# A change to a kernel

A Trainium2 kernel in Tile for eight cores. Each change is traced through the code before it is run; then its result is given, and at the end why.

## The inputs

From the reference program:

~~~python
kernel_name = 'mk_adaln_d1_jaxref_r8_f36996'
_drawn_inputs = setup_float32
def setup_float32(seed: int=0):
    np.random.seed(seed)
    _w = jnp.asarray
    def _L0_attn_setup():
        import jax, jax.numpy as jnp
        import numpy as np
        NH = 16
        key = jax.random.key(0)
        ks = jax.random.split(key, 5)
        B, T, D = (2, 256, 256)
        scale = 0.02
        return {'x': jax.random.normal(ks[0], (B, T, D), dtype=jnp.float32), 'Wq': jax.random.normal(ks[1], (D, D), dtype=jnp.float32) * scale, 'Wk': jax.random.normal(ks[2], (D, D), dtype=jnp.float32) * scale, 'Wv': jax.random.normal(ks[3], (D, D), dtype=jnp.float32) * scale, 'Wo': jax.random.normal(ks[4], (D, D), dtype=jnp.float32) * scale}
    _L0_attn_in = _L0_attn_setup()
    def _L0_ffn_setup():
        import jax, jax.numpy as jnp
        import numpy as np
        TOP_K = 2
        key = jax.random.key(0)
        ks = jax.random.split(key, 5)
        B, S, D, F, E = (2, 128, 256, 512, 8)
        scale_in = 1.0 / np.sqrt(D)
        scale_f = 1.0 / np.sqrt(F)
        return {'hidden_states': jax.random.normal(ks[0], (B, S, D), dtype=jnp.float32), 'gate_w': jax.random.normal(ks[1], (D, E), dtype=jnp.float32) * scale_in, 'w1': jax.random.normal(ks[2], (E, D, F), dtype=jnp.float32) * scale_in, 'w3': jax.random.normal(ks[3], (E, D, F), dtype=jnp.float32) * scale_in, 'w2': jax.random.normal(ks[4], (E, F, D), dtype=jnp.float32) * scale_f}
    _L0_ffn_in = _L0_ffn_setup()
    _L0_c = _w((lambda *s: np.random.randn(*s).astype(np.float32) * 0.05)(4, 256))
    _L0_wmod = _w((lambda *s: np.random.randn(*s).astype(np.float32) * 0.05)(256, 6 * 256) * 256 ** (-0.5))
    _d = {'L0_attn_x': _L0_attn_in['x'], 'L0_attn_Wq': _L0_attn_in['Wq'], 'L0_attn_Wk': _L0_attn_in['Wk'], 'L0_attn_Wv': _L0_attn_in['Wv'], 'L0_attn_Wo': _L0_attn_in['Wo'], 'L0_ffn_gate_w': _L0_ffn_in['gate_w'], 'L0_ffn_w1': _L0_ffn_in['w1'], 'L0_ffn_w3': _L0_ffn_in['w3'], 'L0_ffn_w2': _L0_ffn_in['w2'], 'L0_c': _L0_c, 'L0_wmod': _L0_wmod}
    _x0 = _d['L0_attn_x']
    _d['L0_attn_x'] = jax.random.normal(jax.random.fold_in(jax.random.key(0), 1), (4, 512, 256), dtype=_x0.dtype)
    del _x0
    return _d
def setup_float32(seed=0):
    import zlib
    import numpy as np
    out = dict(_drawn_inputs(seed))
    spreads = {}
    factors = {'L0_attn_Wq': 8.0, 'L0_attn_Wk': 8.0, 'L0_attn_Wv': 8.0, 'L0_attn_Wo': 8.0}
    for name, (base, spread) in spreads.items():
        noise = np.random.default_rng([zlib.crc32(name.encode()), seed]).standard_normal(out[name].shape)
        drawn = base * np.exp(spread * noise) if base else spread * noise
        out[name] = jnp.asarray(drawn.astype(out[name].dtype))
    for name, factor in factors.items():
        out[name] = (out[name] * factor).astype(out[name].dtype)
    return out
def setup_inputs():
    return {k: jnp.asarray(v).astype(jnp.bfloat16) for k, v in setup_float32(0).items()}
~~~

## The kernel

This version passes the check below.

~~~python
import numpy as np
import ml_dtypes
import concourse.bass as bass
from concourse import mybir
F32 = mybir.dt.float32
BF16 = mybir.dt.bfloat16
ACT = mybir.ActivationFunctionType
ALU = mybir.AluOpType
AX = mybir.AxisListType
NE = 8
def input_shard_spec():
    return {
        "L0_attn_x": (("core_a", "core_b"), None, None),
        "L0_c": (("core_a", "core_b"), None),
    }
def kernel(tc, ins, outs):
    nc = tc.nc
    x, c = ins["L0_attn_x"], ins["L0_c"]
    wq, wk, wv, wo = (ins["L0_attn_W" + n] for n in "qkvo")
    gw, w1, w3, w2 = (ins["L0_ffn_" + n] for n in ("gate_w", "w1", "w3", "w2"))
    wmod = ins["L0_wmod"]
    out = outs[0]
    p = np.arange(128)
    k32 = np.arange(32)
    cb = np.zeros((128, 456), np.float32)
    cb[:, 0:128] = np.eye(128)
    cb[:, 128:136] = np.arange(8)[None, :]
    cb[:, 136:264] = (p[:, None] < p[None, :])
    cb[:, 264:328] = np.arange(1, 65)[None, :]
    cbt = nc.inline_tensor(cb.astype(ml_dtypes.bfloat16), name="const_bf")
    ce = np.zeros((32, 11, 128), np.float32)
    for g in range(4):
        ce[:, g, :] = (p[None, :] == 32 * g + k32[:, None])
        ce[g, 4, :] = (p // 32 == g)
        ce[g, 5, :] = np.where(p >= 32 * (g + 1), -30000.0, 0.0)
    ce[:, 6, 0:32] = np.where(k32[None, :] > k32[:, None], -30000.0, 0.0)
    ce[:, 6, 32:64] = np.where(k32[None, :] < k32[:, None], -30000.0, 0.0)
    for par in range(2):
        ce[par, 7 + par, :] = -1.0
        ce[par, 9 + par, :] = -1.0
        for g in range(1, 4):
            ce[2 + g, 9 + par, :] = (p // 32 == g)
    cet = nc.inline_tensor(np.tile(ce.reshape(32, 11 * 128), (4, 1)).astype(ml_dtypes.bfloat16), name="const_mask")
    cf = np.zeros((2, 128, 6), np.float32)
    even = ((p // 16) % 2 == 0).astype(np.float32)
    for h in range(2):
        cf[h, :, 0] = 0.25 * even
        cf[h, :, 1] = 0.25 * (1 - even)
        cf[h, :, 2] = h
        cf[h, :, 3] = 1 - h
        cf[h, :, 4] = -30000.0 * (1 - h)
        cf[h, :, 5] = -30000.0 * h
    cft = nc.inline_tensor(cf.reshape(256, 6), name="const_f")
    h = nc.sync.snap(nc.sync.partition_id() % 2)
    ha = nc.scalar.snap(nc.scalar.partition_id() % 2)
    with (
        tc.sbuf_pool(name="sb", bufs=1) as sb,
        tc.sbuf_pool(name="wk", bufs=3) as wkp,
        tc.psum_pool(name="psA", bufs=6) as psA,
        tc.psum_pool(name="psB", bufs=2) as psB,
    ):
        def pa(dt=F32, n=512):
            return psA.tile([128, n], dt, name="pa", tag="a")
        def pb(shape, dt=F32):
            return psB.tile(shape, dt, name="pb", tag="b")
        dz = sb.tile([128, 512], BF16, name="dz")
        nc.vector.memset(dz[:], 0.0)
        def keep_warm(n, cols=512):
            t = pb([128, 512])
            for _ in range(n):
                nc.tensor.matmul(t[:, 0:cols], lhsT=dz[:, 0:128], rhs=dz[:, 0:cols], start=True, stop=True)
        xb = sb.tile([128, 4, 256], BF16, name="xb")
        cbs = sb.tile([128, 456], BF16, name="cbs")
        ces = sb.tile([128, 11, 128], BF16, name="ces")
        cfs = sb.tile([128, 6], F32, name="cfs")
        wn = sb.tile([128, 4, 2, 256], BF16, name="wn")
        cT = sb.tile([128, 2], BF16, name="cT")
        wm = sb.tile([128, 2, 1536], BF16, name="wm")
        gws = sb.tile([128, 2, 8], BF16, name="gws")
        xr = x[0]
        wmr = wmod.rearrange("(k p) n -> p k n", p=128)
        nc.gpsimd.dma_start(out=cbs[:], in_=cbt[:, :])
        nc.sync.dma_start(out=xb[:, 0, :], in_=xr[bass.ds(h * 128, 128), :])
        nc.scalar.dma_start(out=xb[:, 1, :], in_=xr[bass.ds((1 - ha) * 128, 128), :])
        nc.sync.dma_start(out=xb[:, 2, :], in_=xr[bass.ds((3 - h) * 128, 128), :])
        nc.scalar.dma_start(out=xb[:, 3, :], in_=xr[bass.ds((2 - 2 * ha) * 128, 128), :])
        nc.sync.dma_start(out=wn[:, 1], in_=wk.rearrange("(k p) i -> p k i", p=128))
        nc.scalar.dma_start(out=cT[:], in_=c[0, :].rearrange("(k p) -> p k", p=128))
        nc.sync.dma_start(out=wn[:, 0], in_=wq.rearrange("(k p) i -> p k i", p=128))
        nc.scalar.dma_start(out=wm[:, :, 0:512], in_=wmr[:, :, 0:512])
        nc.sync.dma_start(out=cfs[:], in_=cft[bass.ds(h * 128, 128), :])
        nc.sync.dma_start(out=wn[:, 2], in_=wv.rearrange("(k p) i -> p k i", p=128))
        nc.sync.dma_start(out=ces[:].rearrange("p a b -> p (a b)"), in_=cet[:, :])
        nc.gpsimd.dma_start(out=gws[:], in_=gw.rearrange("(k p) e -> p k e", p=128))
        nc.sync.dma_start(out=wm[:, :, 512:1536], in_=wmr[:, :, 512:1536])
        nc.sync.dma_start(out=wn[:, 3], in_=wo.rearrange("(k p) i -> p k i", p=128))
        w1s, w3s, w2s = [], [], []
        for e in range(NE):
            a = sb.tile([128, 2, 512], BF16, name=f"w1_{e}")
            b = sb.tile([128, 2, 512], BF16, name=f"w3_{e}")
            d = sb.tile([128, 4, 256], BF16, name=f"w2_{e}")
            nc.sync.dma_start(out=a[:], in_=w1[e].rearrange("(k p) f -> p k f", p=128))
            nc.sync.dma_start(out=b[:], in_=w3[e].rearrange("(k p) f -> p k f", p=128))
            nc.sync.dma_start(out=d[:], in_=w2[e].rearrange("(k p) f -> p k f", p=128))
            w1s.append(a); w3s.append(b); w2s.append(d)
        ident = cbs[:, 0:128]
        iota8 = cbs[:, 128:136]
        before = cbs[:, 136:264]
        iota64 = cbs[:, 264:328]
        order = tc.manual_schedule(engines={mybir.EngineType.PE, mybir.EngineType.DVE, mybir.EngineType.Activation, mybir.EngineType.Pool})
        order.__enter__()
        keep_warm(11)
        warm = sb.tile([128, 1], F32, name="warm")
        nc.gpsimd.memset(warm[:], 0.0)
        nc.scalar.activation(warm[:], warm[:], ACT.Tanh)
        th = sb.tile([128, 2], F32, name="th")
        sc = sb.tile([128, 2], BF16, name="sc")
        mod = sb.tile([128, 12], F32, name="mod")
        def mod_cols(js):
            modp = pb([128, 12])
            for j in js:
                for k in range(2):
                    nc.tensor.matmul(modp[:, j:j + 1], lhsT=wm[:, k, j * 128:(j + 1) * 128],
                                     rhs=sc[:, k:k + 1], start=(k == 0), stop=(k == 1))
            return modp
        wT = sb.tile([128, 4, 2, 256], BF16, name="wT")
        def wtrans_pe(w, src):
            t = pb([128, 2, 256], BF16)
            for k in range(2):
                for oc in range(2):
                    nc.tensor.transpose(t[:, k, oc * 128:(oc + 1) * 128],
                                        src[:, oc, k * 128:(k + 1) * 128], ident)
            return t
        def wtrans(w, src):
            nc.scalar.copy(wT[:, w], wtrans_pe(w, src)[:])
        Va = sb.tile([128, 4, 16, 17], BF16, name="Va")
        mt = sb.tile([128, 2, 2, 4, 32], BF16, name="mt")
        nc.gpsimd.memset(mt[:], 0.0)
        for g in range(1, 4):
            nc.gpsimd.memset(mt[0:32 * g, :, :, :, 2 + g], -30000.0)
        nc.gpsimd.memset(Va[:], 1.0)
        st = sb.tile([128, 4, 6], F32, name="st")
        mv = sb.tile([128, 4, 2], F32, name="mv")
        rs = sb.tile([128, 4], F32, name="rs")
        mhalf = sb.tile([128, 4], F32, name="mhalf")
        nc.gpsimd.memset(mhalf[:], -0.5)
        xn = sb.tile([128, 4, 256], BF16, name="xn")
        hT = sb.tile([128, 2, 512], BF16, name="hT")
        def rstd(dst, var, n):
            t = wkp.tile([128, n], F32, name="rt", tag=f"rt{n}")
            nc.vector.tensor_scalar(t[:], var, 1e-5, None, ALU.add)
            nc.gpsimd.tensor_tensor(dst, t[:], mhalf[:, 0:n], ALU.pow)
        def stats(i):
            nc.vector.bn_stats(st[:, i, :], xb[:, i, :])
            nc.vector.bn_aggr(mv[:, i, :], st[:, i, :])
        stats(0)
        stats(1)
        stats(2)
        stats(3)
        rstd(rs[:], mv[:, :, 1], 4)
        wtrans(1, wn[:, 1])
        nc.scalar.activation(th[:], cT[:], ACT.Tanh, scale=0.5)
        nc.vector.tensor_scalar(th[:], th[:], 0.5, 0.5, ALU.mult, ALU.add)
        nc.vector.tensor_tensor(sc[:], th[:], cT[:], ALU.mult)
        keep_warm(1)
        wtrans(0, wn[:, 0])
        keep_warm(1)
        modp = mod_cols(range(4))
        nc.vector.tensor_copy(mod[:, 0:2], modp[:, 0:2])
        nc.vector.tensor_scalar(mod[:, 2:4], modp[:, 2:4], 1.0, None, ALU.add)
        keep_warm(2)
        nmr = sb.tile([128, 4], F32, name="nmr")
        nc.vector.scalar_tensor_tensor(nmr[:], mv[:, :, 0], -1.0, rs[:], ALU.mult, ALU.mult)
        tps = [pa(BF16, 512) for _ in range(2)]
        for i in range(4):
            if i % 2 == 0:
                nc.vector.tensor_scalar(xn[:, i, :], xb[:, i, :], mv[:, i, 0:1], rs[:, i:i + 1],
                                        ALU.subtract, ALU.mult)
            else:
                nc.scalar.activation(xn[:, i, :], xb[:, i, :], ACT.Identity, scale=rs[:, i:i + 1],
                                     bias=nmr[:, i:i + 1])
            for k in range(2):
                nc.tensor.transpose(tps[k][:, i * 128:(i + 1) * 128], xn[:, i, k * 128:(k + 1) * 128], ident)
        wtrans_v = wtrans_pe(2, wn[:, 2])
        nc.vector.tensor_scalar(hT[:, 0, :], tps[0][:], mod[:, 2:3], mod[:, 0:1], ALU.mult, ALU.add)
        nc.scalar.activation(hT[:, 1, :], tps[1][:], ACT.Identity, scale=mod[:, 3:4], bias=mod[:, 1:2])
        nc.scalar.copy(wT[:, 2], wtrans_v[:])
        hx = sb.tile([128, 2, 128], BF16, name="hx")
        nc.vector.tensor_scalar(hx[:], hT[:, :, 0:128], cfs[:, 2:3], None, ALU.mult)
        nc.vector.scalar_tensor_tensor(hx[:], hT[:, :, 256:384], cfs[:, 3:4], hx[:], ALU.mult, ALU.add)
        ih = sb.tile([128, 2, 128], BF16, name="ih")
        for i in range(2):
            nc.gpsimd.tensor_scalar(ih[:, i], ident, cfs[:, 2 + i:3 + i], None, ALU.mult)
        xc = sb.tile([128, 2, 256], BF16, name="xc")
        for i in range(2):
            nc.gpsimd.tensor_scalar(xc[:, i], xb[:, 2 * i, :], mv[:, 2 * i, 0:1], None, ALU.subtract)
        scb = sb.tile([128, 2, 128], BF16, name="scb")
        nc.gpsimd.tensor_copy(scb[:], sc[:].unsqueeze(2).to_broadcast([128, 2, 128]))
        KT = sb.tile([128, 2, 512], BF16, name="KT")
        Qm = sb.tile([128, 2, 2, 3, 128], BF16, name="Qm")
        Vx = sb.tile([128, 2, 272], BF16, name="Vx")
        mT = sb.tile([128, 2, 3, 128], BF16, name="mT")
        def qkproj(cc):
            kp = pa()
            qp = pa()[:, 0:256].rearrange("p (s t) -> p s t", s=2)
            for k in range(2):
                nc.tensor.matmul(qp, lhsT=wT[:, 0, k, cc * 128:(cc + 1) * 128],
                                 rhs=hT[:, k, :].rearrange("p (a b t) -> p a b t", a=2, b=2)[:, :, 0],
                                 start=(k == 0), stop=(k == 1))
            nc.vector.tensor_scalar(Qm[:, 0, cc, 0:2, :], qp, cfs[:, 0:1], None, ALU.mult)
            nc.scalar.activation(Qm[:, 1, cc, 0:2, :], qp, ACT.Copy, scale=cfs[:, 1:2])
            for k in range(2):
                nc.tensor.matmul(kp[:], lhsT=wT[:, 1, k, cc * 128:(cc + 1) * 128], rhs=hT[:, k, :],
                                 start=(k == 0), stop=(k == 1))
            nc.scalar.copy(KT[:, cc], kp[:])
        def qxproj():
            qx = pb([128, 2, 128])
            for cc in range(2):
                for k in range(2):
                    nc.tensor.matmul(qx[:, cc], lhsT=wT[:, 0, k, cc * 128:(cc + 1) * 128], rhs=hx[:, k, :],
                                     start=(k == 0), stop=(k == 1), skip_group_check=True)
            nc.vector.tensor_scalar(Qm[:, 0, :, 2, :], qx[:], cfs[:, 0:1], None, ALU.mult)
            nc.scalar.activation(Qm[:, 1, :, 2, :], qx[:], ACT.Copy, scale=cfs[:, 1:2])
        def vproj():
            for b2 in range(2):
                vp = pa().rearrange("p (b o) -> p b o", b=2)
                for i in range(2):
                    for k in range(2):
                        t0 = (2 * b2 + i) * 128
                        nc.tensor.matmul(vp[:, i, :], lhsT=hT[:, k, t0:t0 + 128], rhs=wT[:, 2, k, :],
                                         start=(k == 0), stop=(k == 1), skip_group_check=True)
                nc.scalar.copy(Va[:, 2 * b2:2 * b2 + 2, :, 0:16], vp.rearrange("p b (h d) -> p b h d", h=16))
        def vxs():
            for sl in range(2):
                nc.gpsimd.tensor_scalar(Vx[:, sl, :], Va[:, 3].rearrange("p h d -> p (h d)"),
                                        cfs[:, 2 + sl:3 + sl], None, ALU.mult)
        def clamp(dst, src, shape, nm):
            m = sb.tile(shape, F32, name=nm + "m")
            s = sb.tile(shape, F32, name=nm + "s")
            g = sb.tile(shape, F32, name=nm + "g")
            nc.gpsimd.tensor_scalar(m[:], src, 0.25, None, ALU.max)
            nc.gpsimd.tensor_scalar(s[:], src, -0.25, None, ALU.min)
            nc.gpsimd.tensor_scalar(g[:], src, 0.0, None, ALU.is_ge)
            nc.gpsimd.tensor_tensor(m[:], m[:], s[:], ALU.subtract)
            nc.gpsimd.tensor_tensor(m[:], m[:], g[:], ALU.mult)
            nc.gpsimd.tensor_tensor(dst, m[:], s[:], ALU.add)
        ga = sb.tile([128, 2], F32, name="ga")
        gb = sb.tile([128, 256], F32, name="gb")
        wog = sb.tile([128, 2, 256], BF16, name="wog")
        sbb = sb.tile([128, 2, 128], BF16, name="sbb")
        ones = sb.tile([128, 128], BF16, name="ones")
        gwc = sb.tile([128, 2, 8], BF16, name="gwc")
        gk = sb.tile([128, 2, 8], F32, name="gk")
        def gate_consts():
            t = pb([128, 2, 8])
            for k in range(2):
                nc.tensor.matmul(t[:, 0], lhsT=ones[:], rhs=gwc[:, k], start=(k == 0), stop=(k == 1), skip_group_check=True)
            for k in range(2):
                nc.tensor.matmul(t[:, 1], lhsT=sbb[:, k], rhs=gws[:, k], start=(k == 0), stop=(k == 1), skip_group_check=True)
            nc.scalar.copy(gk[:], t[:])
        def mod_rest():
            modp2 = pb([128, 512])
            for j in range(4, 10):
                for k in range(2):
                    nc.tensor.matmul(modp2[:, j:j + 1], lhsT=wm[:, k, j * 128:(j + 1) * 128],
                                     rhs=sc[:, k:k + 1], start=(k == 0), stop=(k == 1), skip_group_check=True)
            for k in range(2):
                nc.tensor.matmul(modp2[:, 256:512], lhsT=scb[:, k, :], rhs=wm[:, k, 1280:1536],
                                 start=(k == 0), stop=(k == 1), skip_group_check=True)
            mr = sb.tile([128, 6], F32, name="mr")
            nc.scalar.copy(mr[:], modp2[:, 4:10])
            gbraw = sb.tile([128, 256], F32, name="gbraw")
            nc.scalar.copy(gbraw[:], modp2[:, 256:512])
            nc.gpsimd.tensor_copy(mod[:, 6:8], mr[:, 2:4])
            nc.gpsimd.tensor_scalar(mod[:, 8:10], mr[:, 4:6], 1.0, None, ALU.add)
            nc.gpsimd.memset(ones[:], 1.0)
            nc.gpsimd.tensor_copy(sbb[:], mr[:, 2:4].unsqueeze(2).to_broadcast([128, 2, 128]))
            for k in range(2):
                nc.gpsimd.tensor_scalar(gwc[:, k], gws[:, k], mod[:, 8 + k:9 + k], None, ALU.mult)
            clamp(ga[:], mr[:, 0:2], [128, 2], "ga")
            for oc in range(2):
                nc.gpsimd.tensor_scalar(wog[:, oc, :], wn[:, 3, oc, :], ga[:, oc:oc + 1], None, ALU.mult)
            clamp(gb[:], gbraw[:], [128, 256], "gb")
        mpa = sb.tile([128, 2, 4, 2], F32, name="mpa")
        mpd = sb.tile([128, 2, 4, 2, 2], F32, name="mpd")
        mpx = sb.tile([128, 2, 4, 2], F32, name="mpx")
        def kblk(r0, cc, kb, n=1):
            return KT[r0:r0 + 32, cc, kb * 128:(kb + n) * 128]
        def mmt(r0, o, l, r, st, sp):
            return lambda: nc.tensor.matmul(o, lhsT=l, rhs=r, start=st, stop=sp, tile_position=(r0, 0),
                                            skip_group_check=True)
        def p1(kind, cc, rp):
            mm = []
            rgs = (2 * rp, 2 * rp + 1)
            bk = {rg: pa() for rg in rgs}
            def score(rg, par, c0, c1, slot, kb, st, sp):
                r0 = 32 * rg
                mm.append(mmt(r0, bk[rg][:, c0:c1], Qm[r0:r0 + 32, par, cc, slot, :],
                              KT[r0:r0 + 32, cc, kb * 128:kb * 128 + c1 - c0], st, sp))
            if kind == "a":
                for par in range(2):
                    for rg in rgs:
                        score(rg, par, par * 256, par * 256 + 256, 1, 0, par == 0, True)
            elif kind == "x":
                for par in range(2):
                    for rg in rgs:
                        score(rg, par, par * 128, par * 128 + 128, 2, 3, par == 0, True)
            else:
                for rg in rgs:
                    r0 = 32 * rg
                    mm.append(mmt(r0, bk[rg][:].rearrange("p (c t) -> p c t", c=4), ces[r0:r0 + 32, 4, :],
                                  ces[r0:r0 + 32, 5, :].unsqueeze(1).to_broadcast([32, 4, 128]), True, False))
                for g in range(4):
                    for rg in rgs:
                        r0 = 32 * rg
                        o = bk[rg][:].rearrange("p (c t) -> p c t", c=4)[:, :, 32 * g:32 * g + 32]
                        mm.append(mmt(r0, o, ces[r0:r0 + 32, g, :],
                                      ces[r0:r0 + 32, 6, 0:32].unsqueeze(1).to_broadcast([32, 4, 32]), False, False))
                for sl in range(2):
                    for par in range(2):
                        for rg in rgs:
                            c0 = (sl * 2 + par) * 128
                            score(rg, par, c0, c0 + 128, sl, 2 * sl, False, True)
            def fin():
                for rg in rgs:
                    if kind == "a":
                        d, n, q = mpa[:, cc, rg], 512, 2
                    elif kind == "x":
                        d, n, q = mpx[:, cc, rg], 256, 2
                    else:
                        d, n, q = mpd[:, cc, rg].rearrange("p a b -> p (a b)"), 512, 4
                    nc.vector.tensor_reduce(d, bk[rg][:, 0:n].rearrange("p (q s) -> p q s", q=q), AX.X, ALU.max)
            return mm, fin
        Ps = {}
        def p2(kind, cc, rp):
            mm = []
            rgs = (2 * rp, 2 * rp + 1)
            bk = {rg: pa() for rg in rgs}
            nb = 1 if kind == "x" else 2
            for b2 in range(nb):
                for rg in rgs:
                    r0 = 32 * rg
                    kb, sl = {"a": (b2, 1), "x": (3, 2), "d": (2 * b2, b2)}[kind]
                    mm.append(mmt(r0, bk[rg][:, b2 * 256:b2 * 256 + 256], KT[r0:r0 + 32, cc, kb * 128:kb * 128 + 128],
                                  Qm[r0:r0 + 32, :, cc, sl, :], b2 == 0, False))
            if kind == "d":
                for g in range(4):
                    for rg in rgs:
                        r0 = 32 * rg
                        o = bk[rg][:].rearrange("p (c t) -> p c t", c=4)[:, :, 32 * g:32 * g + 32]
                        mm.append(mmt(r0, o, ces[r0:r0 + 32, g, :],
                                      ces[r0:r0 + 32, 6, 32:64].unsqueeze(1).to_broadcast([32, 4, 32]), False, False))
            for par in range(2):
                for rg in rgs:
                    r0 = 32 * rg
                    o = bk[rg][:, 0:nb * 256].rearrange("p (a b t) -> p a b t", a=nb, b=2)[:, :, par]
                    if kind == "d":
                        l, r = ces[r0:r0 + 32, 9 + par, :], mT[r0:r0 + 32, cc, 0:2, :]
                    elif kind == "a":
                        l, r = ces[r0:r0 + 32, 7 + par, :], mT[r0:r0 + 32, cc, 1, :].unsqueeze(1).to_broadcast([32, 2, 128])
                    else:
                        l, r = ces[r0:r0 + 32, 7 + par, :], mT[r0:r0 + 32, cc, 2:3, :]
                    mm.append(mmt(r0, o, l, r, False, True))
            def fin():
                for rg in rgs:
                    P = wkp.tile([128, nb * 256], BF16, name="P" + kind, tag="P" + kind, bufs=8)
                    nc.scalar.activation(P[:], bk[rg][:, 0:nb * 256], ACT.Exp)
                    Ps[kind, cc, rg] = P
            return mm, fin
        def run(*units):
            n = max(len(u[0]) for u in units)
            for i in range(n):
                for u in units:
                    for m in u[0][i * len(u[0]) // n:(i + 1) * len(u[0]) // n]:
                        m()
            for u in units:
                u[1]()
        def combine(cc, rp):
            g = slice(2 * rp, 2 * rp + 2)
            mm = wkp.tile([128, 2, 2], F32, name="mm", tag="mm")
            nc.vector.tensor_tensor(mm[:], mpd[:, cc, g, 1, :], mpa[:, cc, g], ALU.max)
            nc.vector.scalar_tensor_tensor(mt[:, cc, 0, g, 0:2], mpx[:, cc, g], cfs[:, 4:5], mpd[:, cc, g, 0, :],
                                           ALU.add, ALU.max)
            nc.vector.scalar_tensor_tensor(mt[:, cc, 1, g, 0:2], mpx[:, cc, g], cfs[:, 5:6], mm[:], ALU.add, ALU.max)
        def mtrans(cc, rp):
            t = pb([128, 3, 128])
            p0 = 64 * rp
            m = [mt[:, cc, sl, 2 * rp:2 * rp + 2].rearrange("p g x -> p (g x)") for sl in range(2)]
            for o, l, r, st_ in ((0, 0, ident, True), (1, 1, ident, False), (2, 0, ih[:, 0], False), (2, 1, ih[:, 1], False)):
                nc.tensor.matmul(t[p0:p0 + 64, o], lhsT=m[l], rhs=r, start=st_, stop=True, skip_group_check=True,
                                 tile_position=(0, p0))
            nc.scalar.copy(mT[p0:p0 + 64, cc], t[p0:p0 + 64])
        Os = {}
        def pv(cc, rp):
            if rp == 0:
                Os[cc] = pb([128, 272])
            first = rp == 0
            for kind, col, sl, V in (("a", 0, 1, Vf[0]), ("a", 1, 1, Vf[1]), ("d", 0, 0, Vf[0]), ("d", 1, 1, Vf[2]),
                                     ("x", 0, 0, Vx[:, 0, :]), ("x", 0, 1, Vx[:, 1, :])):
                for rg in (2 * rp, 2 * rp + 1):
                    for par in range(2):
                        hd = cc * 8 + rg * 2 + par
                        o = sl * 136 + (rg * 2 + par) * 17
                        n0 = (col * 2 + par) * 128
                        nc.tensor.matmul(Os[cc][:, o:o + 17], lhsT=Ps[kind, cc, rg][:, n0:n0 + 128],
                                         rhs=V[:, hd * 17:(hd + 1) * 17], start=first, stop=kind == "x",
                                         skip_group_check=True)
                        first = False
        zz = sb.tile([128, 2, 256], BF16, name="zz")
        def norm(cc):
            den = wkp.tile([128, 16], F32, name="den", tag="den")
            Ov = Os[cc][:].rearrange("p (s h d) -> p s h d", s=2, h=8)
            dv = den[:].rearrange("p (s h) -> p s h", s=2)
            nc.vector.reciprocal(dv, Ov[:, :, :, 16])
            for sl in range(2):
                nc.vector.tensor_tensor(zz[:, sl, cc * 128:(cc + 1) * 128].rearrange("p (h d) -> p h d", h=8),
                                        Ov[:, sl, :, 0:16], dv[:, sl].unsqueeze(2).to_broadcast([128, 8, 16]), ALU.mult)
        Vf = [Va[:, i].rearrange("p h d -> p (h d)") for i in range(4)]
        x2 = sb.tile([128, 2, 256], F32, name="x2")
        mine = sb.tile([128, 2, 256], BF16, name="mine")
        def chain(s):
            def t8(nm, dt=F32, n=8, sh=None):
                return wkp.tile(sh or [128, n], dt, name=nm, tag=nm)
            zT = wkp.tile([128, 2, 128], BF16, name="zT", tag="zT")
            t = pb([128, 2, 128], BF16)
            for k in range(2):
                nc.tensor.transpose(t[:, k, :], zz[:, s, k * 128:(k + 1) * 128], ident)
            if s == 0:
                nc.vector.tensor_copy(zT[:], t[:])
            else:
                nc.scalar.copy(zT[:], t[:])
            yield
            A = pa(n=256)
            B = pa().rearrange("p (k t) -> p k t", k=4)[:, 0:2]
            nc.tensor.matmul(A[:], lhsT=ident, rhs=xb[:, 2 * s, :], start=True, stop=False)
            for k in range(2):
                nc.tensor.matmul(A[:], lhsT=zT[:, k, :], rhs=wT[:, 3, k, :], start=False, stop=(k == 1))
            for d in range(2):
                nc.tensor.matmul(B[:, d], lhsT=xc[:, s, d * 128:(d + 1) * 128], rhs=ident, start=(d == 0), stop=False,
                                 skip_group_check=True)
                for k in range(2):
                    nc.tensor.matmul(B[:, d], lhsT=wT[:, 3, k, d * 128:(d + 1) * 128], rhs=zT[:, k, :], start=False,
                                     stop=(k == 1), skip_group_check=True)
            st2, mv2, rs2, nmean, nmr2 = t8("st2", n=6), t8("mv2", n=2), t8("rs2", n=1), t8("nmean", n=1), t8("nmr2", n=1)
            xn2 = wkp.tile([128, 256], BF16, name="xn2", tag="xn2")
            BT = wkp.tile([128, 2, 128], BF16, name="BT", tag="BT")
            nc.vector.bn_stats(st2[:], A[:])
            nc.vector.bn_aggr(mv2[:], st2[:])
            rstd(rs2[:], mv2[:, 1:2], 1)
            nc.vector.tensor_tensor(nmean[:], mv[:, 2 * s, 0:1], mv2[:, 0:1], ALU.subtract)
            nc.scalar.copy(BT[:], B)
            nc.scalar.copy(x2[:, s, :], A[:])
            yield
            lp = pb([128, 8])
            for k in range(2):
                nc.tensor.matmul(lp[:], lhsT=BT[:, k, :], rhs=gwc[:, k, :], start=(k == 0), stop=(k == 1))
            yield
            l0, lg, m8, i8f, nm = t8("l0"), t8("lg"), t8("m8"), t8("i8f"), t8("nm", n=1)
            ex, dn, sm = t8("ex"), t8("dn"), t8("sm", n=1)
            i8 = t8("i8", mybir.dt.uint32)
            oh = t8("oh", BF16, sh=[128, 2, 8])
            sel, posm, cmb = t8("sel", BF16), t8("posm", BF16), t8("cmb", BF16)
            G = wkp.tile([128, 8, 64], BF16, name="G", tag="G", bufs=2)
            GW = wkp.tile([128, 8, 64], BF16, name="GW", tag="GW", bufs=2)
            nc.vector.scalar_tensor_tensor(l0[:], gk[:, 0], nmean[:], lp[:], ALU.mult, ALU.add)
            nc.vector.scalar_tensor_tensor(lg[:], l0[:], rs2[:], gk[:, 1], ALU.mult, ALU.add)
            nc.vector.scalar_tensor_tensor(nmr2[:], mv2[:, 0:1], -1.0, rs2[:], ALU.mult, ALU.mult)
            nc.scalar.activation(xn2[:], A[:], ACT.Identity, scale=rs2[:], bias=nmr2[:])
            nc.vector.max(m8[:], lg[:])
            nc.vector.max_index(i8[:], m8[:], lg[:])
            nc.vector.tensor_copy(i8f[:], i8[:])
            nc.vector.tensor_tensor(oh[:], iota8.unsqueeze(1).to_broadcast([128, 2, 8]),
                                    i8f[:, 0:2].unsqueeze(2).to_broadcast([128, 2, 8]), ALU.is_equal)
            yield
            pp = pb([128, 8])
            for j in range(2):
                nc.tensor.matmul(pp[:], lhsT=before, rhs=oh[:, j], start=(j == 0), stop=(j == 1))
            nc.vector.tensor_tensor(sel[:], oh[:, 0], oh[:, 1], ALU.add)
            nc.vector.scalar_tensor_tensor(posm[:], pp[:], 1.0, sel[:], ALU.add, ALU.mult)
            for hf in range(2):
                nc.vector.tensor_tensor(G[:, 4 * hf:4 * hf + 4], iota64.unsqueeze(1).to_broadcast([128, 4, 64]),
                                        posm[:, 4 * hf:4 * hf + 4].unsqueeze(2).to_broadcast([128, 4, 64]), ALU.is_equal)
            yield
            X = wkp.tile([128, 2, 512], BF16, name="X", tag="X", bufs=2)
            Gf = G[:].rearrange("p e c -> p (e c)")
            GWf = GW[:].rearrange("p e c -> p (e c)")
            GT = wkp.tile([128, 4, 128], BF16, name="GT", tag="GT", bufs=2)
            xg = [pa() for _ in range(2)]
            for hf in range(2):
                c0, c1 = hf * 256, hf * 256 + 256
                for k in range(2):
                    nc.tensor.matmul(xg[hf][:, k * 256:k * 256 + 256], lhsT=xn2[:, k * 128:(k + 1) * 128], rhs=Gf[:, c0:c1],
                                     start=True, stop=True, skip_group_check=True)
                nc.vector.tensor_scalar(X[:, 0, c0:c1], xg[hf][:, 0:256], mod[:, 8:9], mod[:, 6:7], ALU.mult, ALU.add)
                nc.scalar.activation(X[:, 1, c0:c1], xg[hf][:, 256:512], ACT.Identity, scale=mod[:, 9:10], bias=mod[:, 7:8])
            XG[s] = (X, GT)
            yield
            nc.vector.tensor_scalar(nm[:], m8[:, 0:1], -0.5, None, ALU.mult)
            nc.scalar.activation(ex[:], m8[:], ACT.Tanh, bias=nm[:], scale=0.5)
            yield
            nc.vector.tensor_scalar(dn[:], ex[:], -1.0, 1.0, ALU.mult, ALU.add)
            nc.vector.reciprocal(dn[:], dn[:])
            nc.vector.scalar_tensor_tensor(ex[:], ex[:], 1.0, dn[:], ALU.add, ALU.mult)
            nc.vector.tensor_reduce(sm[:], ex[:], AX.X, ALU.add)
            yield
            nc.vector.reciprocal(sm[:], sm[:])
            nc.vector.tensor_scalar(ex[:, 0:2], ex[:, 0:2], sm[:], None, ALU.mult)
            nc.vector.tensor_scalar(cmb[:], oh[:, 0], ex[:, 0:1], None, ALU.mult)
            nc.vector.scalar_tensor_tensor(cmb[:], oh[:, 1], ex[:, 1:2], cmb[:], ALU.mult, ALU.add)
            nc.gpsimd.tensor_tensor(GW[:], G[:], cmb[:].unsqueeze(2).to_broadcast([128, 8, 64]), ALU.mult)
            yield
            gt = pb([128, 4, 128], BF16)
            for pr in range(4):
                nc.tensor.transpose(gt[:, pr], GWf[:, pr * 128:(pr + 1) * 128], ident)
            nc.scalar.copy(GT[:], gt[:])
        XG = {}
        def ffn(s):
            X, GT = XG[s]
            hids = []
            ys = []
            def down(pr):
                yp = pa(n=256)
                for f in range(4):
                    for i in range(2):
                        nc.tensor.matmul(yp[64 * i:64 * i + 64, :], lhsT=hids[pr][:, i, f, :],
                                         rhs=w2s[2 * pr + i][:, f, :], start=(f == 0), stop=(f == 3),
                                         tile_position=(0, 64 * i), skip_group_check=True)
                y = wkp.tile([128, 256], BF16, name="y", tag="y", bufs=8)
                nc.vector.tensor_tensor(y[:], yp[:], gb[:], ALU.mult)
                ys.append(y)
            def up(e):
                pr, i = divmod(e, 2)
                if i == 0:
                    hids.append(wkp.tile([128, 2, 4, 64], BF16, name="hid", tag="hid", bufs=8))
                hid = hids[pr]
                gu = pa().rearrange("p (w f c) -> p w f c", w=2, f=4)
                for w, ws in ((0, w1s[e]), (1, w3s[e])):
                    for f in range(4):
                        for k in range(2):
                            nc.tensor.matmul(gu[:, w, f], lhsT=ws[:, k, f * 128:(f + 1) * 128],
                                             rhs=X[:, k, e * 64:(e + 1) * 64], start=(k == 0), stop=(k == 1),
                                             skip_group_check=True)
                sg = wkp.tile([128, 4, 64], BF16, name="sg", tag="sg", bufs=8)
                nc.scalar.activation(sg[:], gu[:, 0], ACT.Silu)
                nc.vector.tensor_tensor(hid[:, i], gu[:, 1], sg[:], ALU.mult)
            def scatter():
                acc = pb([128, 256])
                for pr in range(4):
                    nc.tensor.matmul(acc[:], lhsT=GT[:, pr], rhs=ys[pr][:], start=(pr == 0), stop=(pr == 3))
                nc.vector.tensor_tensor(mine[:, s, :], acc[:], x2[:, s, :], ALU.add)
            return up, down, scatter
        qkproj(0)
        qkproj(1)
        mod_rest()
        qs = [(0, 0), (0, 1), (1, 0), (1, 1)]
        run(p1("a", *qs[0]))
        qxproj()
        run(p1("d", *qs[0]))
        vproj()
        run(p1("x", *qs[0]))
        gate_consts()
        vxs()
        for i in range(1, 4):
            q, pq = qs[i], qs[i - 1]
            combine(*pq)
            run(p1("a", *q))
            mtrans(*pq)
            run(p1("d", *q), p2("a", *pq))
            if i >= 2:
                pv(*qs[i - 2])
            if i == 1:
                wtrans(3, wog[:])
                keep_warm(1)
            run(p1("x", *q), p2("d", *pq))
            if i == 3:
                norm(0)
            run(p2("x", *pq))
        combine(*qs[3])
        keep_warm(1)
        mtrans(*qs[3])
        run(p2("a", *qs[3]))
        run(p2("d", *qs[3]))
        pv(*qs[2])
        run(p2("x", *qs[3]))
        nc.scalar.activation(warm[:], warm[:], ACT.Silu)
        pv(*qs[3])
        norm(1)
        def store(s):
            every = sb.tile([128, 8, 256], BF16, name=f"every{s}")
            with tc.collective(replica_groups=[list(range(8))], shared_outs=[every[:]], sems=1) as cc:
                (recv,) = cc.sems
                cc.remote_dma_broadcast_einops(every[:], mine[:, s], remote_sem=recv, repeat="R p f -> S p R f")
                cc.wait_inc(recv, 16, acquire=[every[:]])
            ev = every[:].rearrange("p (b h) d -> p b h d", h=2)
            for hh in range(2):
                r0 = hh * 128 if s == 0 else (3 - hh) * 128
                nc.sync.dma_start(out=out[:, r0:r0 + 128, :].rearrange("b p d -> p b d"), in_=ev[:, :, hh, :])
        h0, h1 = chain(0), chain(1)
        keep_warm(2)
        next(h0)
        next(h1)
        next(h0)
        next(h1)
        keep_warm(1)
        next(h0)
        next(h1)
        keep_warm(4)
        next(h0)
        next(h0)
        keep_warm(3)
        next(h0)
        keep_warm(1)
        up, down, scat = ffn(0)
        up(0)
        next(h1)
        up(1)
        next(h1)
        up(2)
        next(h0)
        up(3)
        next(h1)
        down(0)
        up(4)
        next(h0)
        up(5)
        next(h0)
        down(1)
        up(6)
        next(h1)
        up(7)
        next(h1)
        down(2)
        next(h0, None)
        up1, down1, scat1 = ffn(1)
        up1(0)
        next(h1)
        up1(1)
        down(3)
        up1(2)
        scat()
        store(0)
        up1(3)
        down1(0)
        next(h1, None)
        up1(4)
        up1(5)
        down1(1)
        up1(6)
        up1(7)
        down1(2)
        keep_warm(1)
        down1(3)
        scat1()
        order.__exit__(None, None, None)
        store(1)
~~~

## The check

Each version is built for the chip and then run in the instruction-level simulator with its race detector on. The run must end, and the outputs must be finite and agree with the reference within bounds. A version can fail by a data race, a semaphore race, a deadlock, NaN or inf, wrong values, a read of memory that it has not written, or a refusal by the build. The simulator fills memory that was never written with NaN and refuses most reads of bytes that still belong to an earlier tile. Tile gives a tile its slot at its first write; tiles of one tag take their slots in the order in which the code first writes them, while other ready work may be reordered; a deadlock over slots is found when the kernel is built. The race detector takes semaphore waits and drains, with what follows from them, as order. Queue order serves between TensorE's matmuls and transposes, except in the row-tile case below; on another engine it does not order a compute instruction's write after an earlier compute instruction's read, whatever the distance. It also counts as data races, when nothing orders them, two engines on one PSUM bank and 32-partition quadrant, reads included; two matmuls from different row tiles of one tiling mode into one bank and quadrant; and two Pool instructions in which different Q7 cores both read or both write the same 16 partitions, the cores being counted from each operand's start partition. A wait on an engine's compute instruction covers its earlier compute instructions. Most reads of SBUF or PSUM bytes last written under another tensor's name are refused, padding included.

## Change 1, to the kernel above

~~~diff
--- before.py
+++ after.py
@@ -166,28 +166,25 @@
         wtrans(0, wn[:, 0])
         keep_warm(1)
         modp = mod_cols(range(4))
+        nmr = sb.tile([128, 4], F32, name="nmr")
+        tps = [pa(BF16, 512) for _ in range(2)]
+        nc.vector.scalar_tensor_tensor(nmr[:], mv[:, :, 0], -1.0, rs[:], ALU.mult, ALU.mult)
+        nc.scalar.activation(xn[:, 1, :], xb[:, 1, :], ACT.Identity, scale=rs[:, 1:2], bias=nmr[:, 1:2])
+        for i in (0, 2, 3):
+            nc.vector.tensor_scalar(xn[:, i, :], xb[:, i, :], mv[:, i, 0:1], rs[:, i:i + 1], ALU.subtract, ALU.mult)
         nc.vector.tensor_copy(mod[:, 0:2], modp[:, 0:2])
         nc.vector.tensor_scalar(mod[:, 2:4], modp[:, 2:4], 1.0, None, ALU.add)
-        keep_warm(2)
-        nmr = sb.tile([128, 4], F32, name="nmr")
-        nc.vector.scalar_tensor_tensor(nmr[:], mv[:, :, 0], -1.0, rs[:], ALU.mult, ALU.mult)
-        tps = [pa(BF16, 512) for _ in range(2)]
-        for i in range(4):
-            if i % 2 == 0:
-                nc.vector.tensor_scalar(xn[:, i, :], xb[:, i, :], mv[:, i, 0:1], rs[:, i:i + 1],
-                                        ALU.subtract, ALU.mult)
-            else:
-                nc.scalar.activation(xn[:, i, :], xb[:, i, :], ACT.Identity, scale=rs[:, i:i + 1],
-                                     bias=nmr[:, i:i + 1])
+        keep_warm(1)
+        for i in (0, 2, 1, 3):
             for k in range(2):
                 nc.tensor.transpose(tps[k][:, i * 128:(i + 1) * 128], xn[:, i, k * 128:(k + 1) * 128], ident)
         wtrans_v = wtrans_pe(2, wn[:, 2])
         nc.vector.tensor_scalar(hT[:, 0, :], tps[0][:], mod[:, 2:3], mod[:, 0:1], ALU.mult, ALU.add)
         nc.scalar.activation(hT[:, 1, :], tps[1][:], ACT.Identity, scale=mod[:, 3:4], bias=mod[:, 1:2])
-        nc.scalar.copy(wT[:, 2], wtrans_v[:])
         hx = sb.tile([128, 2, 128], BF16, name="hx")
-        nc.vector.tensor_scalar(hx[:], hT[:, :, 0:128], cfs[:, 2:3], None, ALU.mult)
-        nc.vector.scalar_tensor_tensor(hx[:], hT[:, :, 256:384], cfs[:, 3:4], hx[:], ALU.mult, ALU.add)
+        def make_hx():
+            nc.vector.tensor_scalar(hx[:], hT[:, :, 0:128], cfs[:, 2:3], None, ALU.mult)
+            nc.vector.scalar_tensor_tensor(hx[:], hT[:, :, 256:384], cfs[:, 3:4], hx[:], ALU.mult, ALU.add)
         ih = sb.tile([128, 2, 128], BF16, name="ih")
         for i in range(2):
             nc.gpsimd.tensor_scalar(ih[:, i], ident, cfs[:, 2 + i:3 + i], None, ALU.mult)
@@ -208,7 +205,7 @@
                                  rhs=hT[:, k, :].rearrange("p (a b t) -> p a b t", a=2, b=2)[:, :, 0],
                                  start=(k == 0), stop=(k == 1))
             nc.vector.tensor_scalar(Qm[:, 0, cc, 0:2, :], qp, cfs[:, 0:1], None, ALU.mult)
-            nc.scalar.activation(Qm[:, 1, cc, 0:2, :], qp, ACT.Copy, scale=cfs[:, 1:2])
+            nc.vector.tensor_scalar(Qm[:, 1, cc, 0:2, :], qp, cfs[:, 1:2], None, ALU.mult)
             for k in range(2):
                 nc.tensor.matmul(kp[:], lhsT=wT[:, 1, k, cc * 128:(cc + 1) * 128], rhs=hT[:, k, :],
                                  start=(k == 0), stop=(k == 1))
@@ -258,6 +255,7 @@
             for k in range(2):
                 nc.tensor.matmul(t[:, 1], lhsT=sbb[:, k], rhs=gws[:, k], start=(k == 0), stop=(k == 1), skip_group_check=True)
             nc.scalar.copy(gk[:], t[:])
+        gbraw = sb.tile([128, 256], F32, name="gbraw")
         def mod_rest():
             modp2 = pb([128, 512])
             for j in range(4, 10):
@@ -269,7 +267,6 @@
                                  start=(k == 0), stop=(k == 1), skip_group_check=True)
             mr = sb.tile([128, 6], F32, name="mr")
             nc.scalar.copy(mr[:], modp2[:, 4:10])
-            gbraw = sb.tile([128, 256], F32, name="gbraw")
             nc.scalar.copy(gbraw[:], modp2[:, 256:512])
             nc.gpsimd.tensor_copy(mod[:, 6:8], mr[:, 2:4])
             nc.gpsimd.tensor_scalar(mod[:, 8:10], mr[:, 4:6], 1.0, None, ALU.add)
@@ -278,9 +275,9 @@
             for k in range(2):
                 nc.gpsimd.tensor_scalar(gwc[:, k], gws[:, k], mod[:, 8 + k:9 + k], None, ALU.mult)
             clamp(ga[:], mr[:, 0:2], [128, 2], "ga")
+        def wog_make():
             for oc in range(2):
                 nc.gpsimd.tensor_scalar(wog[:, oc, :], wn[:, 3, oc, :], ga[:, oc:oc + 1], None, ALU.mult)
-            clamp(gb[:], gbraw[:], [128, 256], "gb")
         mpa = sb.tile([128, 2, 4, 2], F32, name="mpa")
         mpd = sb.tile([128, 2, 4, 2, 2], F32, name="mpd")
         mpx = sb.tile([128, 2, 4, 2], F32, name="mpx")
@@ -392,9 +389,6 @@
             nc.scalar.copy(mT[p0:p0 + 64, cc], t[p0:p0 + 64])
         Os = {}
         def pv(cc, rp):
-            if rp == 0:
-                Os[cc] = pb([128, 272])
-            first = rp == 0
             for kind, col, sl, V in (("a", 0, 1, Vf[0]), ("a", 1, 1, Vf[1]), ("d", 0, 0, Vf[0]), ("d", 1, 1, Vf[2]),
                                      ("x", 0, 0, Vx[:, 0, :]), ("x", 0, 1, Vx[:, 1, :])):
                 for rg in (2 * rp, 2 * rp + 1):
@@ -403,13 +397,19 @@
                         o = sl * 136 + (rg * 2 + par) * 17
                         n0 = (col * 2 + par) * 128
                         nc.tensor.matmul(Os[cc][:, o:o + 17], lhsT=Ps[kind, cc, rg][:, n0:n0 + 128],
-                                         rhs=V[:, hd * 17:(hd + 1) * 17], start=first, stop=kind == "x",
+                                         rhs=V[:, hd * 17:(hd + 1) * 17], start=False, stop=kind == "x",
                                          skip_group_check=True)
-                        first = False
+        def open_o(cc):
+            Os[cc] = pb([128, 512])
+            nc.tensor.matmul(Os[cc][:], lhsT=dz[:, 0:128], rhs=dz[:], start=True, stop=False, skip_group_check=True)
+        def kw(cc, n):
+            for _ in range(n):
+                nc.tensor.matmul(Os[cc][:, 272:512], lhsT=dz[:, 0:128], rhs=dz[:, 0:240], start=False, stop=False,
+                                 skip_group_check=True)
         zz = sb.tile([128, 2, 256], BF16, name="zz")
         def norm(cc):
             den = wkp.tile([128, 16], F32, name="den", tag="den")
-            Ov = Os[cc][:].rearrange("p (s h d) -> p s h d", s=2, h=8)
+            Ov = Os[cc][:, 0:272].rearrange("p (s h d) -> p s h d", s=2, h=8)
             dv = den[:].rearrange("p (s h) -> p s h", s=2)
             nc.vector.reciprocal(dv, Ov[:, :, :, 16])
             for sl in range(2):
@@ -468,6 +468,7 @@
             nc.scalar.activation(xn2[:], A[:], ACT.Identity, scale=rs2[:], bias=nmr2[:])
             nc.vector.max(m8[:], lg[:])
             nc.vector.max_index(i8[:], m8[:], lg[:])
+            yield
             nc.vector.tensor_copy(i8f[:], i8[:])
             nc.vector.tensor_tensor(oh[:], iota8.unsqueeze(1).to_broadcast([128, 2, 8]),
                                     i8f[:, 0:2].unsqueeze(2).to_broadcast([128, 2, 8]), ALU.is_equal)
@@ -491,6 +492,9 @@
                 for k in range(2):
                     nc.tensor.matmul(xg[hf][:, k * 256:k * 256 + 256], lhsT=xn2[:, k * 128:(k + 1) * 128], rhs=Gf[:, c0:c1],
                                      start=True, stop=True, skip_group_check=True)
+            yield
+            for hf in range(2):
+                c0, c1 = hf * 256, hf * 256 + 256
                 nc.vector.tensor_scalar(X[:, 0, c0:c1], xg[hf][:, 0:256], mod[:, 8:9], mod[:, 6:7], ALU.mult, ALU.add)
                 nc.scalar.activation(X[:, 1, c0:c1], xg[hf][:, 256:512], ACT.Identity, scale=mod[:, 9:10], bias=mod[:, 7:8])
             XG[s] = (X, GT)
@@ -552,37 +556,51 @@
         qkproj(0)
         qkproj(1)
         mod_rest()
+        make_hx()
+        nc.scalar.copy(wT[:, 2], wtrans_v[:])
         qs = [(0, 0), (0, 1), (1, 0), (1, 1)]
         run(p1("a", *qs[0]))
         qxproj()
         run(p1("d", *qs[0]))
         vproj()
+        vxs()
+        wog_make()
+        clamp(gb[:], gbraw[:], [128, 256], "gb")
         run(p1("x", *qs[0]))
         gate_consts()
-        vxs()
+        open_o(0)
         for i in range(1, 4):
             q, pq = qs[i], qs[i - 1]
             combine(*pq)
             run(p1("a", *q))
+            if i < 3:
+                kw(0, 3)
             mtrans(*pq)
             run(p1("d", *q), p2("a", *pq))
-            if i >= 2:
-                pv(*qs[i - 2])
+            if i == 2:
+                pv(*qs[0])
+            if i == 3:
+                norm(0)
+                open_o(1)
+            else:
+                kw(0, 2)
+            run(p1("x", *q), p2("d", *pq))
             if i == 1:
                 wtrans(3, wog[:])
-                keep_warm(1)
-            run(p1("x", *q), p2("d", *pq))
-            if i == 3:
-                norm(0)
             run(p2("x", *pq))
+            if i == 2:
+                kw(0, 2)
+                pv(*qs[1])
         combine(*qs[3])
-        keep_warm(1)
+        kw(1, 4)
         mtrans(*qs[3])
+        kw(1, 2)
         run(p2("a", *qs[3]))
         run(p2("d", *qs[3]))
         pv(*qs[2])
         run(p2("x", *qs[3]))
         nc.scalar.activation(warm[:], warm[:], ACT.Silu)
+        kw(1, 4)
         pv(*qs[3])
         norm(1)
         def store(s):
@@ -596,44 +614,50 @@
                 r0 = hh * 128 if s == 0 else (3 - hh) * 128
                 nc.sync.dma_start(out=out[:, r0:r0 + 128, :].rearrange("b p d -> p b d"), in_=ev[:, :, hh, :])
         h0, h1 = chain(0), chain(1)
+        keep_warm(4)
+        next(h0)
+        next(h1)
+        keep_warm(1)
+        next(h0)
+        keep_warm(1)
+        next(h0)
+        next(h1)
         keep_warm(2)
         next(h0)
-        next(h1)
-        next(h0)
-        next(h1)
-        keep_warm(1)
         next(h0)
         next(h1)
         keep_warm(4)
         next(h0)
-        next(h0)
+        next(h1)
         keep_warm(3)
         next(h0)
-        keep_warm(1)
+        next(h0)
+        keep_warm(2)
+        next(h1)
+        next(h0)
         up, down, scat = ffn(0)
         up(0)
+        next(h0)
         next(h1)
         up(1)
-        next(h1)
+        next(h0)
         up(2)
-        next(h0)
         up(3)
+        next(h1)
         next(h1)
         down(0)
         up(4)
-        next(h0)
         up(5)
-        next(h0)
+        next(h1)
         down(1)
+        next(h0, None)
         up(6)
         next(h1)
         up(7)
         next(h1)
         down(2)
-        next(h0, None)
         up1, down1, scat1 = ffn(1)
         up1(0)
-        next(h1)
         up1(1)
         down(3)
         up1(2)
~~~

### Trace

1. The diff in order.
   - Front: `nmr`, `tps` and the `xn` work move ahead of the `mod` copies. Slice 3 of `xn` moves from ACT to DVE. One keep-warm matmul goes, and the transpose order becomes 0, 2, 1, 3.
   - The `wT[:, 2]` copy and the `hx` pair move after `mod_rest()`.
   - `Qm[:, 1, cc, 0:2]` moves from ACT to DVE.
   - `gbraw` becomes an outer tile. `wog_make`, the `gb` clamp and `vxs` move behind `vproj`.
   - `pv` loses its allocation and its `first`. `open_o` and `kw` are added on tag "b", and `norm` slices 0:272.
   - `chain` gains two yields, after `max_index` and after the `xg` matmuls.
   - The driver loop and the `next` sequence are reordered.

2. Front. `xn[:, 1]` on ACT reads `nmr`, which DVE writes two lines above, and `rs` from the earlier `rstd`. Slices 0, 2 and 3 come from DVE, so all four exist before `for i in (0, 2, 1, 3)` transposes them. Each transpose overwrites its own 128 bf16 columns. The Trainium skill's PSUM page says a 2-byte transpose never accumulates and lands correctly at unit step with even runs, so column order is irrelevant. `mod[:, 0:4]` is still written before `hT` reads it.

3. Can holding `wtrans_v` across `mod_rest` exhaust tag "b" (2 slots)? The tiles are `modp`, a keep-warm tile, `wtrans_v`, `modp2`, `qx`. `modp` is freed by the two DVE `mod` copies, which do not wait on later PE work. `wtrans_v` holds one slot, and `modp2` takes the one that the keep-warm or `modp` left. ACT then runs the `mr` copy, the `gbraw` copy and the `wT[:, 2]` copy. PE reaches `qx` later, and its slot comes free from ACT copies that need only earlier PE work. No cycle. `vproj`, the first reader of `wT[:, 2]`, comes after the copy in code.

4. `make_hx` precedes `qxproj`, the only reader of `hx`. `Qm[:, 1, cc, 0:2, :]` and `qp` are both [128, 2, 128], with one PSUM input and a scalar pointer in SBUF: legal on DVE. `kp` and `qp` are different tiles, hence different banks, so the ACT copy of `kp` does not meet the DVE reads.

5. Pool moves. `vxs` reads `Va[:, 3]`, written by the second ACT copy in `vproj`, which is earlier in code. `wog_make` reads `ga`, clamped in `mod_rest`. `wtrans(3, wog[:])` comes at i = 1, after it. `gb` is first read in `down`, and `gbraw` is filled under that same name in `mod_rest`. `gate_consts` needs `gwc`, `sbb` and `ones`, all ahead of `vxs` on Pool. Nothing on Pool waits for `gate_consts`.

6. Does `start=False` in every `pv` matmul add to stale data? `open_o` writes all 512 columns on 128 partitions with `start=True` from `dz`, which is zero. The PSUM page states that this clears the bank's bits and sets those of the written columns, so columns 0:272 hold 0 with bits set and `pv` adds. `kw` writes columns 272:512, which is 240, matching `dz[:, 0:240]`, and never touches a head's 17 columns. The last one ends at 136 + 7·17 + 17 = 272. The sum is unchanged.

7. Trips of the loop. Before it: `open_o(0)`.
   - i = 1: `kw(0,3)`, `mtrans(qs[0])`, `kw(0,2)`, `p2` of d, `wtrans(3)`, `p2` of x.
   - i = 2: `mtrans(qs[1])`, `pv(qs[0])` with its a, d and x probabilities made at i = 1; `kw`; then `p2` x of qs[1], `kw`, `pv(qs[1])`.
   - i = 3: no `kw(0, …)`; `mtrans(qs[2])`, `norm(0)`, `open_o(1)`.
   
   After the loop `pv(qs[2])` and `pv(qs[3])` use `Os[1]`, then `norm(1)`. Both halves of each `Os` are complete before its `norm`, and no PE write to that tile follows the `norm`.

8. `Os[0]` occupies one "b" slot from `open_o(0)` to `norm(0)`, so `mtrans` and `wtrans(3)` share the other. Each is freed by an ACT copy emitted right behind it, which waits only on its own PE work. At i = 3 `open_o(1)` needs either the mT copy or `norm(0)`, and DVE reaches `norm(0)` after reductions whose matmuls precede `open_o(1)` on PE. No loop of waits.

9. Are the warm matmuls a cross-row-tile hazard? `open_o`, `kw` and `pv` all use the full K = 128. The K = 32 tiles of `p1` and `p2` write only "a" banks, each row group its own. The waits for slot reuse follow the DVE or ACT readers. Queue order then serves within `Os`.

10. Does leaving `stop=False` in columns 272:512 matter? The page says `last_mm` has no observable effect. `norm` reads only 0:272, whose final "x" writes carry `stop=True`, and the opening and warm matmuls carry `skip_group_check=True`. How a never-closed skipped group is treated is not printed; the printed flags ask for no group check.

11. `chain` now has 11 yields, so 12 segments: zT, A/B, lp, logits, one-hot, G, xg, X, tanh, dn, GW, gt. The `h0` calls run 1, 2, 3, 4, 5, 6, 7, 8, 9 before `ffn(0)`. `XG[0]` is set in segment 8, so `ffn(0)` finds it. Then 10 after `up(0)`, 11 after `up(1)`, 12 with `None` after `down(1)`. The `h1` calls: 1 to 5 before `ffn(0)`, 6, 7, 8, 9, 10, 11 by `down(2)`, and `next(h1, None)` as 12 after `down1(0)`. `XG[1]` exists before `ffn(1)`. No bare `next` meets StopIteration. GT0 is written before `scat()`, GT1 before `scat1()`.

12. Slots there. Tag "b": `lp` of h1 is held from its segment 3 to 4, across `keep_warm(4)` and `pp` of h0. The free slot serves both in turn: `keep_warm` ends without a reader, and `posm` frees `pp` in the same segment. In strict rotation `pp` would need `lp`'s slot, but slots come from a free pool. The former order held `lp` of h1 across `pp` of h0 as well, so rotation would have stopped that one. Tag "a": at most A0, B0, A1, B1 before segment 4. Both A tiles have been read by `xn2` before h0 segment 7 takes two `xg`. With `gu` and `yp` drained by their own readers, six slots suffice.

13. Rotating tags `G`, `GW`, `X`, `GT` have 2 buffers for two chains. P tags see 8 tiles in 8 buffers, and `hid` and `y` 8 in 8. SBUF does not grow.

14. Weighing. No race, stale read or cycle was found. The riskiest new access is the accumulation of `pv` into a bank opened by another matmul. `rhs=dz[:], start=True` over all 512 columns closes it. The remaining doubt is the never-stopped warm columns and the tight "b" slots. The forecast is a pass.

Verdict before the run: it passes the check (chance of passing: 88 in 100).

### Result

The version passed the check.

## Why change 1 passed

A near version deadlocked:

~~~text
concourse.bass_interp.DeadlockException: Deadlock detected!
Tile pb_718 (needed by I-719, InstMatmult from kernel.py::387) is waiting for a slot of tag 'b' of pool 'psB' (bufs=2); all of that tag's slots are held by pb_441, pb_701.
If the tiles on a line above must be live at the same time, raise bufs= for their tag or give some of them another tag.
Core 0, ins I-720, InstMatmult from kernel.py::387 deadlocked waiting for instruction I-719, InstMatmult from kernel.py::387 to start in instruction I-720
Core 0, ins I-721, InstMatmult from kernel.py::387 deadlocked waiting for instruction I-720, InstMatmult from kernel.py::387 to start in instruction I-721
[cut]
~~~

From that version to this one:

~~~diff
--- before.py
+++ after.py
@@ -572,13 +572,17 @@
         for i in range(1, 4):
             q, pq = qs[i], qs[i - 1]
-            oc = 0 if i < 3 else 1
             combine(*pq)
             run(p1("a", *q))
-            kw(oc, 3)
+            if i < 3:
+                kw(0, 3)
             mtrans(*pq)
             run(p1("d", *q), p2("a", *pq))
             if i == 2:
                 pv(*qs[0])
-            kw(oc, 2)
+            if i == 3:
+                norm(0)
+                open_o(1)
+            else:
+                kw(0, 2)
             run(p1("x", *q), p2("d", *pq))
             if i == 1:
@@ -588,7 +592,5 @@
                 kw(0, 2)
                 pv(*qs[1])
-                open_o(1)
         combine(*qs[3])
-        norm(0)
         kw(1, 4)
         mtrans(*qs[3])
~~~

The tightest place is tag "b" with `bufs=2`. `Os[cc]` holds one slot from `open_o(cc)` until `norm(cc)` has read it, so everything else, `mtrans` included, lives on the other. In trip i = 3 the code emits `mtrans(*pq)` first, then `norm(0)`, then `open_o(1)`. `mtrans` takes the slot free beside `Os[0]`, and its ACT copy into `mT` releases it. `Os[1]` opens only once `norm(0)` stands in the DVE order with all its inputs already issued.

The near version called `open_o(1)` at the end of trip i = 2 and `norm(0)` only after `combine(*qs[3])`. Both accumulators were then live when trip i = 3 reached `mtrans(*pq)`. The message shows this: `pb_718` waits while `pb_441` and `pb_701` hold both slots, likely `Os[0]` and `Os[1]`. It is needed by I-719, likely the first of `mtrans`'s four matmuls. `norm(0)`, which would free a slot, stood on DVE behind `combine(*qs[3])`. That needs maxima of scores whose matmuls PE issues after I-719, so the waits close a cycle.

The rule comes from the message and Tile's slot behaviour: a slot returns only after the tile's last access. That deadlock gave no program, so nothing reaches a chip.

The trace in hindsight. The forecast was right. Step 8 decided it: one "b" slot from `open_o(0)` to `norm(0)`, the other shared, and `norm(0)` on DVE depending only on PE work issued before `open_o(1)`. Step 7 supplies the order that this rests on. One detail is false: step 2 says that DVE writes `nmr` two lines above the ACT write of `xn[:, 1]`, but it is the line directly above; the order that the step relies on holds. Recounts of 11 yields, 12 segments, the `next` positions, 240 warm columns and the end at 272 agree with the code. Step 14 named the accumulation into the opened bank as the riskiest access; the near version's run puts the narrower margin in step 8. Step 10 left open how the never-stopped group is treated, and the pass settles that for the build and simulator. The pass also settles step 14's doubt about the tight slots.

To carry over. When an accumulator is opened earlier or kept longer in a two-slot PSUM tag, list the tiles live at each later allocation of that tag, and check that the reader which frees a slot does not sit, in its engine's order, behind work that needs the blocked matmul.
